# A change to a kernel

A Trainium2 kernel in raw Bass. Each change is traced through the code before it is run; then its result is given, and at the end why.

## The inputs

From the reference program:

~~~python
kernel_name = 'mk_gnn_resnorm_d4_gnn_r32_79ebe5'
~~~

The reference program's inputs, by name, type and shape:

~~~text
x: float32 [256, 768]
src: int32 [4352]
dst: int32 [4352]
L0_gnn_W1: float32 [768, 6144]
L0_gnn_a_src1: float32 [8, 768]
L0_gnn_a_dst1: float32 [8, 768]
L0_gnn_b1: float32 [6144]
L0_gnn_W2: float32 [6144, 768]
L0_gnn_a_src2: float32 [1, 768]
L0_gnn_a_dst2: float32 [1, 768]
L0_gnn_b2: float32 [768]
L1_gnn_W: float32 [768, 768]
L1_gnn_b: float32 [768]
L2_gnn_W1: float32 [768, 2048]
L2_gnn_att_src1: float32 [4, 512]
L2_gnn_att_dst1: float32 [4, 512]
L2_gnn_b1: float32 [2048]
L2_gnn_W2: float32 [2048, 768]
L2_gnn_att_src2: float32 [1, 768]
L2_gnn_att_dst2: float32 [1, 768]
L2_gnn_b2: float32 [768]
L3_gnn_W: float32 [64, 64]
L3_gnn_attn_l: float32 [1, 12, 64]
L3_gnn_attn_r: float32 [1, 12, 64]
L3_gnn_W_res: float32 [64, 64]
~~~

## The kernel

This version passes the check below. Parts that the changes do not touch are left out, as marked.

~~~python
from contextlib import ExitStack
import concourse.bass as bass
from concourse import mybir
F32 = mybir.dt.float32
F32R = mybir.dt.float32r
BF16 = mybir.dt.bfloat16
I32 = mybir.dt.int32
ALU = mybir.AluOpType
ACT = mybir.ActivationFunctionType
P = 128
BANK = 512
NEG_SLOPE = 0.2
# ... lines 13 to 15 left out
class GatLayer:
    def __init__(self, heads, width, att, head, pair, w1, w2, w2_used, w1_k, w2_k):
        self.heads, self.width = heads, width
        self.att, self.head, self.pair = att, head, pair
        self.w1, self.w2, self.w2_used = w1, w2, w2_used
        self.w1_k, self.w2_k = w1_k, w2_k
        self.blocks = width // P
        self.pairs = self.blocks // 2
def gnn_kernel(nc, x, src, dst,
# ... lines 25 to 28 left out
    N, D = x.shape
    T = N // P
    KD = D // P
    XP = KD // 2
    EC = src.shape[0] // P
    H0, C0 = l0_as1.shape
    H2, C2 = l2_as1.shape
    H3, C3 = l3_al.shape[1], l3_al.shape[2]
    assert T == 2 and KD % 2 == 0 and C0 == D and H3 * C3 == D and 2 * C3 == P and EC % 2 == 0
    KU = KD // 2
    UNIT = KU * D
    RING = T * D // N
    LEAD = EC % RING + RING
    L0 = GatLayer(H0, C0, att=0, head=0, pair=0, w1=0, w2=0, w2_used=0, w1_k=KU, w2_k=KU)
    L2 = GatLayer(H2, C2, att=H0 + 1, head=H0, pair=H0 * L0.pairs, w1=H0, w2=H0 + 1,
                  w2_used=2 * H0, w1_k=KU, w2_k=C2 // P // 2)
    HEAD_PIECES = {D: [(0, BANK), (BANK, D - BANK)], C2: [(0, C2)]}
    ACC_PIECES = [[(0, BANK), (BANK, D - BANK)], [(0, D - BANK), (D - BANK, BANK)]]
    with ExitStack() as ctx:
        def sb(name, shape, dt=F32):
            return ctx.enter_context(nc.sbuf_tensor(name, shape, dt))
        def sem(name):
            return ctx.enter_context(nc.semaphore(name))
        w_raw = sb("w_raw", [P, 4, UNIT])
        w_hi = sb("w_hi", [P, 4, UNIT], F32R)
        w_lo = sb("w_lo", [P, 4, UNIT], F32R)
        x_nat = sb("x_nat", [P, T, D])
        xb = sb("xb", [P, T, D])
        xt_hi = sb("xt_hi", [P, KD, N], F32R)
        xt_lo = sb("xt_lo", [P, KD, N], F32R)
        h_raw = sb("h_raw", [P, T, D])
        h_hi = sb("h_hi", [P, T, D], F32R)
        h_lo = sb("h_lo", [P, T, D], F32R)
        z = sb("z", [P, KD, N])
        z_pos = sb("z_pos", [P, 2, N])
        z_hi = sb("z_hi", [P, KD, N], F32R)
        z_lo = sb("z_lo", [P, KD, N], F32R)
        att_vec = sb("att_vec", [P, 2, D])
        product = sb("product", [P, 2, D], BF16)
        count = sb("count", [P, T, N])
        absent = sb("absent", [P, T, N])
        count_loop = sb("count_loop", [P, T, N])
        absent_loop = sb("absent_loop", [P, T, N])
        conv_t = sb("conv_t", [P, T, N])
# ... lines 73 to 75 left out
        logit = sb("logit", [P, T, N])
# ... lines 77 to 79 left out
        expd = sb("expd", [P, T, N])
        attn = sb("attn", [P, T, N])
        denom = sb("denom", [P, T])
        rdenom = sb("rdenom", [P, T])
        at_hi = sb("at_hi", [P, T, N], F32R)
        at_lo = sb("at_lo", [P, T, N], F32R)
# ... lines 86 to 97 left out
        zeros = sb("zeros", [P, P], F32R)
        iota_i = sb("iota_i", [P, N], I32)
        iota_b = sb("iota_b", [P, N], BF16)
        edge_i = sb("edge_i", [P, 2, EC], I32)
        edge_f = sb("edge_f", [P, 2, EC])
        degree = sb("degree", [P, T])
        dinv = sb("dinv", [P, T])
        w3 = sb("w3", [P, P])
        w3res = sb("w3res", [P, P])
        attn3_t = sb("attn3_t", [P, 2 * H3])
        w3_att = sb("w3_att", [P, KD, 4])
        onehot = h_raw[:, :, :].rearrange("p t d -> p (t d)").bitcast(BF16)[:, 0:RING * 2 * N]\
            .rearrange("p (c e n) -> p c e n", c=RING, e=2)
# ... lines 111 to 123 stand in the diff
        count_t = cut(T * N).rearrange("p (t n) -> p t n", t=T)
        exp3 = cut(2 * 2 * T * N).rearrange("p (b e t n) -> p b e t n", b=2, e=2, t=T)
        weight3 = cut(2 * T * N).rearrange("p (b t n) -> p b t n", b=2, t=T)
        discard3 = z[:, :, :].rearrange("p k n -> p (k n)").bitcast(BF16).rearrange("p (j n) -> p j n", n=N)
        sel3 = w_hi[0:2 * H3, 0, 0:H3 * P].rearrange("p (h n) -> p h n", h=H3)
        src_rows = w_hi[0:2 * H3, 1, 0:N]
        dst_rows = w_hi[0:2 * H3, 1, N:3 * N]
        src_parts = w_hi[:, 1, 3 * N:3 * N + T * 2 * H3].rearrange("p (t a h) -> p t a h", t=T, a=2)
        dst_parts = w_hi[:, 2, 0:T * 4 * H3].rearrange("p (t r a h) -> p t r a h", t=T, r=2, a=2)
        sel_col = sb("sel_col", [P, H3])
        score3 = sb("score3", [P, T, 2, H3])
        fifth3 = sb("fifth3", [P, T, 2, H3])
        top3 = sb("top3", [P, T, H3])
        neg_top3 = sb("neg_top3", [P, T, H3])
        neg_max3 = sb("neg_max3", [P, T, H3])
        shift3 = sb("shift3", [P, T, 2, H3])
        denom3 = sb("denom3", [P, T, H3])
        rdenom3 = sb("rdenom3", [P, T, H3])
        heads_ps = ctx.enter_context(nc.psum_tensor("heads_ps", [P, 4 * BANK], F32))
# ... lines 143 to 148 stand in the diff
        bias_landed = sem("bias_landed")
        vec_landed = sem("vec_landed")
        raw_landed = [sem(f"raw_landed{j}") for j in range(4)]
        split_hi = [sem(f"split_hi{j}") for j in range(4)]
        split_lo = [sem(f"split_lo{j}") for j in range(4)]
# ... lines 154 to 158 left out
        onehot_ready = sem("onehot_ready")
        onehot_used = sem("onehot_used")
        count_ready = sem("count_ready")
        degree_ready = sem("degree_ready")
        dinv_ready = sem("dinv_ready")
        conv_scaled = sem("conv_scaled")
        conv_turned = sem("conv_turned")
        conv_ready = sem("conv_ready")
        padded_turned = sem("padded_turned")
        padded_copied = sem("padded_copied")
        w3_scored = sem("w3_scored")
        w3_ready = sem("w3_ready")
# ... lines 171 to 174 left out
        h_done = sem("h_done")
# ... lines 176 to 196 left out
        z_ready = sem("z_ready")
        z_hi_ready = sem("z_hi_ready")
        z_lo_ready = sem("z_lo_ready")
        out_done = sem("out_done")
# ... lines 201 to 239 left out
        def pair_ps(ps, p):
            return ps[:, p * BANK:(p + 1) * BANK].rearrange("p (c n) -> p c n", c=2)
        def src_bank(p):
            return pair_ps(misc_ps, 0) if p == 0 else pair_ps(acc_ps, p % 3)
        def wide_ps(t, g):
            o = (2 * t + g) * BANK
            return heads_ps[:, o:o + KD // 2 * KC].rearrange("p (k n) -> p k n", k=KD // 2)
        def features_ps(t, g):
            return wide_ps(t, g)[:, :, 0:P].rearrange("p k (c n) -> p k c n", c=2)
        def sums_ps(t, g):
            o = (2 * t + g) * BANK
            return heads_ps[:, o:o + HG * (C3 + 1)].rearrange("p (h n) -> p h n", h=HG)
# ... lines 252 to 254 left out
        def _(sp):
            def load_first(L, w1, i):
                w = w1.rearrange("(k p) n -> p k n", p=P)
                for j in range(2):
                    if not (L is L0 and isinstance(i, int) and i == 0):
                        sp.wait_ge(split_lo[j], i + L.w1)
                    sp.dma_start(
                        w_raw[:, j, 0:L.w1_k * L.width].rearrange("p (k n) -> p k n", k=L.w1_k),
                        w[:, j * L.w1_k:(j + 1) * L.w1_k, bass.ds(i * L.width, L.width)],
                    ).then_inc(raw_landed[j], 16)
            def load_second(L, w2, i):
                w = w2.rearrange("(k p) n -> p k n", p=P)
                for j in range(2):
                    if not (L is L0 and isinstance(i, int) and i == 0):
                        sp.wait_ge(split_lo[2 + j], i + L.w2)
                    sp.dma_start(
                        w_raw[:, 2 + j, 0:L.w2_k * D].rearrange("p (k n) -> p k n", k=L.w2_k),
                        w[:, bass.ds(i * L.blocks + j * L.w2_k, L.w2_k), :],
                    ).then_inc(raw_landed[2 + j], 16)
            def load_vectors(L, a_src, a_dst, i):
                width = a_src.shape[1]
                if not (L is L0 and isinstance(i, int) and i == 0):
                    sp.wait_ge(scores_ready, i * 2 * T + 2 * T * L.att)
                for e, a in enumerate((a_src, a_dst)):
                    row = a[bass.ds(i, 1), :] if a.shape[0] > 1 else a[0:1, :]
                    sp.dma_start(att_vec[:, e, 0:width], row.broadcast_to([P, width]))\
                        .then_inc(vec_landed, 16)
            def load_vectors2(L, a_src, a_dst):
                sp.wait_ge(scores_ready, 2 * T * (L.att + L.heads))
                for e, a in enumerate((a_src, a_dst)):
                    sp.dma_start(att_vec[:, e, :], a[0:1, :].broadcast_to([P, D])).then_inc(vec_landed, 16)
# ... lines 286 to 296 left out
            sp.dma_start(padded[0:nb0, 0, :], l0_b1.rearrange("(a p) -> a p", p=P)).then_inc(padded_landed, 16)
            sp.dma_start(padded[0:nb2, 1, :], l2_b1.rearrange("(a p) -> a p", p=P)).then_inc(padded_landed, 16)
            for c in range(2):
                sp.dma_start(padded[0:C3, 2, c * C3:(c + 1) * C3], l3_w).then_inc(padded_landed, 16)
                sp.dma_start(padded[0:C3, 3, c * C3:(c + 1) * C3], l3_wres).then_inc(padded_landed, 16)
            sp.dma_start(padded[0:H3, 4, 0:C3], l3_al[0, :, :]).then_inc(padded_landed, 16)
            sp.dma_start(padded[H3:2 * H3, 4, 0:C3], l3_ar[0, :, :]).then_inc(padded_landed, 16)
# ... lines 304 to 307 left out
            with sp.Fori(1, L0.heads - 1) as i:
# ... lines 309 to 311 left out
            load_vectors(L0, l0_as1, l0_ad1, H0 - 1)
            load_first(L2, l2_w1, 0)
            load_second(L0, l0_w2, H0 - 1)
            load_vectors2(L0, l0_as2, l0_ad2)
            w = l1_w.rearrange("(k p) n -> p k n", p=P)
            for j in range(2):
                sp.wait_ge(split_lo[2 + j], H0)
                sp.dma_start(w_raw[:, 2 + j, :].rearrange("p (k n) -> p k n", k=KU),
                             w[:, j * KU:(j + 1) * KU, :]).then_inc(raw_landed[2 + j], 16)
# ... lines 321 to 325 left out
            with sp.Fori(1, L2.heads - 1) as i:
# ... lines 327 to 337 left out
        def _(act):
            act.dma_start(edge_i[:, 1, :], src.rearrange("(p c) -> p c", p=P)).then_inc(edges_landed, 16)
            def split_slot(j, use, size):
                act.wait_ge(raw_landed[j], 16 * use + 16)
                act.activation(w_hi[:, j, 0:size], w_raw[:, j, 0:size], ACT.Copy).then_inc(split_hi[j], 1)
            def first_slots(L, i):
                for j in range(2):
                    if not (L is L0 and isinstance(i, int) and i == 0):
                        act.wait_ge(h_done, T * (L.head + i))
                    split_slot(j, i + L.w1, L.w1_k * L.width)
            def second_slot(L, i, j):
                if L is L2 and isinstance(i, int) and i == 0:
                    act.wait_ge(out_done, T * 2)
                elif not (isinstance(i, int) and i == 0):
                    act.wait_ge(w2_used, i * 2 + (L.w2_used - 2 + j + 1))
                split_slot(2 + j, i + L.w2, L.w2_k * D)
            def xt_high(e):
                for p in range(XP):
                    act.wait_ge(xt_turned, XP * e + p + 1)
                    act.activation(xt_hi[:, 2 * p:2 * p + 2, :], pair_ps(acc_ps, p), ACT.Copy)\
# ... lines 358 to 363 left out
            def head(L, i, next_first):
                a = i + L.att
                first = L is L0 and isinstance(i, int) and i == 0
                last = isinstance(i, int) and i == L.heads - 1
                for t in range(T):
                    act.wait_ge(h_done, (i + L.head) * T + t + 1)
                    if t == 0 and not first:
                        act.wait_ge(h_lo_ready, i + L.head)
                    act.activation(h_raw[:, t, 0:L.width], heads_ps[:, 2 * t * BANK:2 * t * BANK + L.width],
                                   ACT.Copy).then_inc(h_copied, 1)
# ... lines 374 to 379 stand in the diff
                second_slot(L, i, 0)
                act.wait_ge(attn_turned, a + 1)
                act.activation(at_hi[:, :, :].rearrange("p s n -> p (s n)"), misc_ps[:, :], ACT.Copy)\
                    .then_inc(at_hi_ready, 1)
# ... lines 384 to 386 left out
                def elu_half(p):
                    g = i * L.pairs + (L.pair + p)
                    act.wait_ge(agg_done, g + 1)
                    if not first:
                        act.wait_ge(z_lo_ready, i * L.pairs + (L.pair + p + 1 - L.pairs))
                    for c in range(2):
                        k = 2 * p + c
                        act.activation(z[:, k, :], pair_ps(heads_ps, AGG_BANK[p])[:, c, :], ACT.Exp,
                                       bias=bias_now[:, 0, k:k + 1]).then_inc(elu_exp, 1)
                def z_high(p):
                    act.wait_ge(z_ready, i * L.pairs + (L.pair + p + 1))
                    act.activation(z_hi[:, 2 * p:2 * p + 2, :], z[:, 2 * p:2 * p + 2, :], ACT.Copy)\
                        .then_inc(z_hi_ready, 1)
                for p in range(L.pairs):
# ... lines 401 to 403 left out
                z_high(L.pairs - 1)
                if not last:
                    second_slot(L, i, 1)
            def second_attention(L, next_slots):
                a = L.att + L.heads
                act.wait_ge(h_lo_ready, L.head + L.heads)
                for t in range(T):
                    act.wait_ge(w2_used, t + (L.w2_used + 2 * L.heads - 1))
                    act.activation(h_raw[:, t, :], acc_ps[:, t * D:(t + 1) * D], ACT.Copy)\
                        .then_inc(h_copied, 1)
                for j in next_slots:
                    split_slot(j, H0, UNIT)
                exps(a)
                act.wait_ge(attn_turned, a + 1)
                act.activation(at_f32.rearrange("p s n -> p (s n)"), misc_ps[:, :], ACT.Copy)\
# ... lines 419 to 429 stand in the diff
            head(L0, L0.heads - 1, (L2, 0))
            second_attention(L0, [2, 3])
            xt_high(1)
            xt_high(2)
            head(L2, 0, (L2, 1))
            with act.Fori(1, L2.heads - 1) as i:
# ... lines 436 to 439 left out
            act.activation(count_t[:, :, :].rearrange("p t n -> p (t n)"), misc_ps[:, :], ACT.Copy)\
                .then_inc(count_t_ready, 1)
            for p in range(XP):
                act.wait_ge(xt_turned, XP * 3 + p + 1)
                act.activation(xt3[:, 2 * p:2 * p + 2, :], pair_ps(acc_ps, p), ACT.Copy).then_inc(xt3_ready, 1)
            act.wait_ge(src_turned, 1)
            act.activation(src_rows, misc_ps[0:2 * H3, 0:N], ACT.Copy).then_inc(src_rows_ready, 1)
            act.wait_ge(res3_done, 1)
            for t in range(T):
                act.activation(xb[:, t, :], acc_ps[:, t * D:(t + 1) * D], ACT.Copy).then_inc(res3_ready, 1)
            for t in range(T):
                for g in range(2):
                    act.activation(ft3[:, t, g * HG:(g + 1) * HG, 0:C3], features_ps(t, g), ACT.Copy)\
                        .then_inc(ft3_ready, 1)
            act.wait_ge(dst_turned, 1)
            act.activation(dst_rows, misc_ps[0:2 * H3, :], ACT.Copy).then_inc(dst_rows_ready, 1)
            for h in range(H3):
# ... lines 457 to 459 left out
                for s in range(T):
                    for e, by_src in enumerate((score3, fifth3)):
                        ins = act.activation(exp3[:, h % 2, e, s, :], pair_ps(acc_ps, h % 3)[:, e, :], ACT.Exp,
# ... lines 463 to 465 left out
        def _(pool):
            pool.memset(z[:, :, :], 0.0).then_inc(padded_zeroed, 1)
            pool.iota(iota_i[:, :], pattern=[[1, N]], base=0, channel_multiplier=0).then_inc(iota_ready, 1)
            pool.memset(ident[:, :], 0.0).then_inc(consts_zeroed, 1)
            pool.memset(ones[:, :], 1.0)
            pool.memset(zeros[:, :].bitcast(F32), 0.0)
            pool.memset(w3[:, :], 0.0)
            pool.memset(w3res[:, :], 0.0)
            pool.memset(w3_att[:, :, :], 0.0)
# ... lines 475 to 478 left out
            def low_slot(j, use, size):
                pool.wait_ge(split_hi[j], use + 1)
                pool.tensor_tensor(w_lo[:, j, 0:size], w_raw[:, j, 0:size], w_hi[:, j, 0:size].bitcast(F32),
                                   ALU.subtract).then_inc(split_lo[j], 1)
            def head(L, i, next_first):
                last = isinstance(i, int) and i == L.heads - 1
                if last:
                    low_slot(3, i + L.w2, L.w2_k * D)
                else:
                    Ln, n = next_first
                    low_slot(1, n + Ln.w1, Ln.w1_k * Ln.width)
                for p in range(L.pairs):
                    pool.wait_ge(z_hi_ready, i * L.pairs + (L.pair + p + 1))
                    ks = slice(2 * p, 2 * p + 2)
                    pool.tensor_tensor(z_lo[:, ks, :], z[:, ks, :], z_hi[:, ks, :].bitcast(F32),
                                       ALU.subtract).then_inc(z_lo_ready, 1)
                if not last:
                    low_slot(3, i + L.w2, L.w2_k * D)
                elif next_first is not None:
                    Ln, n = next_first
                    low_slot(1, n + Ln.w1, Ln.w1_k * Ln.width)
# ... lines 500 to 514 left out
            low_slot(0, 0, UNIT)
            pool.wait_ge(degree_ready, 1)
            pool.tensor_tensor(dinv[:, :], degree[:, :], minus_half[:, :], ALU.pow).then_inc(dinv_ready, 1)
# ... lines 518 to 520 left out
            with pool.Fori(1, L0.heads - 1) as i:
                head(L0, i, (L0, i + 1))
            head(L0, L0.heads - 1, (L2, 0))
            low_slot(3, H0, UNIT)
# ... lines 525 to 529 left out
            with pool.Fori(1, L2.heads - 1) as i:
# ... lines 531 to 533 left out
            pool.tensor_copy(w3_wide[:, :, 0:P], w3[:, :].rearrange("p (a n) -> p a n", a=1).broadcast_to([P, KD, P]))
            pool.tensor_copy(w3_wide[:, :, P:KC], w3_att[:, :, :]).then_inc(w3_widened, 1)
            pool.memset(ft3[:, :, :, C3:C3 + 1], 1.0)
            pool.tensor_tensor(sel_col[0:2 * H3, :], ident[0:2 * H3, 0:H3], ident[0:2 * H3, H3:2 * H3], ALU.add)\
                .then_inc(sel_col_ready, 1)
            pool.wait_ge(sel_col_ready, 1)
            pool.tensor_copy(sel3, sel_col[0:2 * H3, :].rearrange("p (h a) -> p h a", a=1)
                             .broadcast_to([2 * H3, H3, P])).then_inc(sel_ready, 1)
# ... lines 542 to 544 left out
        def _(dve):
            def low_slot(j, use, size):
                dve.wait_ge(split_hi[j], use + 1)
                dve.tensor_tensor(w_lo[:, j, 0:size], w_raw[:, j, 0:size], w_hi[:, j, 0:size].bitcast(F32),
                                  ALU.subtract).then_inc(split_lo[j], 1)
            def xt_low(e):
                for p in range(XP):
                    dve.wait_ge(xt_hi_ready, XP * e + p + 1)
                    ks = slice(2 * p, 2 * p + 2)
                    dve.tensor_tensor(xt_lo[:, ks, :], pair_ps(acc_ps, p), xt_hi[:, ks, :].bitcast(F32),
                                      ALU.subtract).then_inc(xt_lo_ready, 1)
            def attention(a, width, masks, low_h):
                counts, missing = masks
                dve.wait_ge(vec_landed, a * 32 + 32)
                for t in range(T):
                    dve.wait_ge(h_copied, a * T + t + 1)
                    for e, score in enumerate((score_src, score_dst)):
                        if t:
                            dve.wait_ge(scores_ready, a * 2 * T + e + 1)
                        dve.tensor_tensor_reduce(product[:, e, 0:width], h_raw[:, t, 0:width],
                                                 att_vec[:, e, 0:width], 1.0, 0.0, ALU.mult, ALU.add,
# ... lines 566 to 570 left out
                if low_h is not None:
# ... lines 572 to 574 left out
                for d in range(T):
                    ins = dve.tensor_tensor_reduce(logit[:, d, :], misc_ps[:, 0:N], missing[:, d, :], 1.0, -3e38,
# ... lines 577 to 587 left out
                    .then_inc(logit_ready, 1)
                for d in range(T):
                    dve.wait_ge(exp_ready, a * T + d + 1)
                    ins = dve.tensor_tensor_reduce(attn[:, d, :], expd[:, d, :], counts[:, d, :], 1.0, ATT_EPS,
                                                   ALU.mult, ALU.add, denom[:, d:d + 1])
# ... lines 593 to 598 stand in the diff
                nb = 0 if L is L0 else L0.heads * L0.blocks
                dve.tensor_copy(bias_now[:, :, 0:L.blocks], bias_col[:, :, bass.ds(i * L.blocks + nb, L.blocks)])\
                    .then_inc(bias_now_ready, 1)
                def low_h():
                    for t in range(T):
                        dve.wait_ge(h_hi_ready, (i + L.head) * T + t + 1)
                        if t == T - 1:
                            dve.wait_ge(scores_spread, a + 1)
# ... lines 607 to 612 stand in the diff
                    ins = dve.tensor_scalar(attn[:, d, :], attn[:, d, :], rdenom[:, d:d + 1], None, ALU.mult)
                ins.then_inc(attn_ready, 1)
                dve.wait_ge(at_hi_ready, i + (L.head + 1))
                dve.tensor_tensor(at_lo[:, :, :].rearrange("p s n -> p (s n)"), misc_ps[:, :],
                                  at_hi[:, :, :].rearrange("p s n -> p (s n)").bitcast(F32), ALU.subtract)\
                    .then_inc(at_lo_ready, 1)
                last = isinstance(i, int) and i == L.heads - 1
                if last:
                    low_slot(2, i + L.w2, L.w2_k * D)
                else:
                    Ln, n = next_first
                    low_slot(0, n + Ln.w1, Ln.w1_k * Ln.width)
                for p in range(L.pairs):
                    dve.wait_ge(elu_exp, i * (2 * L.pairs) + 2 * (L.pair + p + 1))
                    if p:
                        dve.wait_ge(z_ready, i * L.pairs + (L.pair + p))
                    for c in range(2):
                        k = 2 * p + c
                        ins = dve.tensor_scalar(z_pos[:, c, :], pair_ps(heads_ps, AGG_BANK[p])[:, c, :],
                                                bias_now[:, 1, k:k + 1], bias_now[:, 2, k:k + 1], ALU.max, ALU.add)
                    ins.then_inc(elu_pos, 1)
                    dve.wait_ge(elu_pos, i * L.pairs + (L.pair + p + 1))
                    ks = slice(2 * p, 2 * p + 2)
                    dve.scalar_tensor_tensor(z[:, ks, :], z[:, ks, :], 1.0, z_pos[:, :, :], ALU.min, ALU.add)\
                        .then_inc(z_ready, 1)
                if not last:
                    low_slot(2, i + L.w2, L.w2_k * D)
                elif next_first is not None:
                    Ln, n = next_first
                    low_slot(0, n + Ln.w1, Ln.w1_k * Ln.width)
            def layer_norm(l, sum_tile):
                for t in range(T):
                    if l < 3:
                        dve.wait_ge(out_done, T * l + t + 1)
                    sum_tile(t).then_inc(y_ready, 1)
                    dve.wait_ge(y_ready, T * l + t + 1)
                    for c in range(2):
                        ins = dve.bn_stats(stats[:, t, c, :], y[:, t, c * (D // 2):(c + 1) * (D // 2)])
# ... lines 651 to 653 left out
                        .then_inc(var_ready, 1)
                for t in range(T):
                    dve.wait_ge(rstd_ready, T * l + t + 1)
                    dve.tensor_scalar(x_nat[:, t, :], y[:, t, :], mean_var[:, t, 0:1], rstd[:, t:t + 1],
# ... lines 658 to 663 stand in the diff
                    return dve.scalar_tensor_tensor(y[:, t, :], heads_ps[:, 2 * t * BANK:2 * t * BANK + D],
                                                    rdenom[:, t:t + 1], xb[:, t, :], ALU.mult, ALU.add)
                layer_norm(l, attended)
            dve.wait_ge(iota_ready, 1)
# ... lines 668 to 671 left out
            def onehots(c, b):
                for e in range(2):
                    ins = dve.tensor_scalar(onehot[:, b, e, :], iota_b[:, :], edge_f[:, e, bass.ds(c, 1)], None,
                                            ALU.is_equal)
                ins.then_inc(onehot_ready, 1)
            for c in range(LEAD):
# ... lines 678 to 689 stand in the diff
            dve.wait_ge(consts_ready, 1)
            dve.tensor_copy(count_loop[:, :, :], count[:, :, :]).then_inc(count_ready, 1)
            dve.wait_ge(count_ready, 2)
            for t in range(T):
# ... lines 694 to 699 left out
            dve.tensor_scalar(absent[:, :, :], count[:, :, :], 0.0, MASKED, ALU.is_equal, ALU.mult)
# ... lines 701 to 703 left out
            dve.tensor_copy(attn3_t[:, :], acc_ps[:, BANK:BANK + 2 * H3])
            dve.tensor_copy(bias_col[:, 0, 0:nb0], acc_ps[:, 0:nb0])
            dve.tensor_copy(bias_col[:, 0, nb0:NB], acc_ps[:, P:P + NB - nb0])
            for c in range(2):
                q = slice(c * C3, (c + 1) * C3)
                dve.tensor_copy(w3[q, q], acc_ps[q, 2 * P:2 * P + C3])
                ins = dve.tensor_copy(w3res[q, q], acc_ps[q, 3 * P:3 * P + C3])
            ins.then_inc(padded_copied, 1)
            dve.wait_ge(dinv_ready, 1)
            for t in range(T):
                ins = dve.tensor_scalar(attn[:, t, :], count_loop[:, t, :], dinv[:, t:t + 1], None, ALU.mult)
            ins.then_inc(conv_scaled, 1)
# ... lines 716 to 734 stand in the diff
            layer_norm(1, lambda t: dve.tensor_tensor(y[:, t, :], heads_ps[:, 2 * t * BANK:2 * t * BANK + D],
                                                      xb[:, t, :], ALU.add))
            xt_low(2)
            head(L2, 0, looped, (L2, 1))
            with dve.Fori(1, L2.heads - 1) as i:
# ... lines 740 to 742 left out
            for t in range(T):
                dve.wait_ge(ft3_done, t + 1)
                for g in range(2):
                    scored = wide_ps(t, g)[:, :, P:KC].rearrange("p k (e c) -> p e k c", e=2)
                    ins = dve.tensor_copy(score3[:, t, :, g * HG:(g + 1) * HG]
                                          .rearrange("p e (k c) -> p e k c", c=2), scored)
# ... lines 749 to 756 left out
            for p in range(H3 // 2):
# ... lines 758 to 760 left out
                ps = src_bank(p)
                for c in range(2):
                    for d in range(T):
                        ins = dve.tensor_tensor_reduce(discard3[:, (4 * p + 2 * c + d) % 12, :], ps[:, c, :],
# ... lines 765 to 767 left out
            dve.wait_ge(masked3, H3 // 2)
# ... lines 769 to 782 left out
            def normalise3(g):
                dve.wait_ge(agg3_done, HG * (g + 1))
                hs = slice(g * HG, (g + 1) * HG)
                for t in range(T):
                    ins = dve.tensor_scalar(denom3[:, t, hs], sums_ps(t, g)[:, :, C3], ATT_EPS, None, ALU.max)
# ... lines 788 to 791 left out
                for t in range(T):
                    for j in range(HG):
                        h = g * HG + j
                        ins = dve.scalar_tensor_tensor(y[:, t, h * C3:(h + 1) * C3], sums_ps(t, g)[:, j, 0:C3],
                                                       rdenom3[:, t, h:h + 1], xb[:, t, h * C3:(h + 1) * C3],
# ... lines 797 to 799 left out
            for h in range(H3):
# ... lines 801 to 817 left out
        def _(pe):
            def product_d(slots, width, use, per_slot):
                for t in range(T):
                    for k in range(KD):
                        j = slots + k // per_slot
                        o = (k % per_slot) * width
                        if t == 0 and k % per_slot == 0:
                            pe.wait_ge(split_lo[j], use + 1)
                        tile_k = slice(t * P, (t + 1) * P)
                        for x_part, w_parts in ((xt_hi, (w_hi, w_lo)), (xt_lo, (w_hi,))):
                            for w_part in w_parts:
                                for at, size in HEAD_PIECES[width]:
                                    ins = pe.matmul(heads_ps[:, 2 * t * BANK + at:2 * t * BANK + at + size],
# ... lines 831 to 837 stand in the diff
                    j = 2 + k // L.w2_k
                    o = (k % L.w2_k) * D
                    if k % 2 == 0:
                        pe.wait_ge(z_hi_ready, i * L.pairs + (L.pair + k // 2 + 1))
                    if k % L.w2_k == 0:
                        pe.wait_ge(split_lo[j], i + (L.w2 + 1))
                    for t in range(T):
                        for w_part in (w_hi, w_lo):
                            for at, size in ACC_PIECES[t]:
                                pe.matmul(acc_ps[:, t * D + at:t * D + at + size],
                                          z_hi[:, k, t * P:(t + 1) * P], w_part[:, j, o + at:o + at + size],
                                          start=False, stop=False, skip_group_check=True)
                for t in range(T):
                    for at, size in ACC_PIECES[t]:
                        for k in range(L.blocks):
                            j = 2 + k // L.w2_k
                            o = (k % L.w2_k) * D
                            if t == 0 and at == 0 and k % 2 == 0:
                                pe.wait_ge(z_lo_ready, i * L.pairs + (L.pair + k // 2 + 1))
                            ins = pe.matmul(acc_ps[:, t * D + at:t * D + at + size],
                                            z_lo[:, k, t * P:(t + 1) * P], w_hi[:, j, o + at:o + at + size],
                                            start=False, stop=False, skip_group_check=True)
                        if (t, at) in ((1, 0), (1, D - BANK)):
                            ins.then_inc(w2_used, 1)
            def product_z(L, i, ks):
                for k in ks:
                    j = 2 + k // L.w2_k
                    o = (k % L.w2_k) * D
                    if k % 2 == 0:
                        pe.wait_ge(z_lo_ready, i * L.pairs + (L.pair + k // 2 + 1))
                    if k % L.w2_k == 0:
                        pe.wait_ge(split_lo[j], i + (L.w2 + 1))
                    for t in range(T):
                        for z_part, w_parts in ((z_hi, (w_hi, w_lo)), (z_lo, (w_hi,))):
                            for w_part in w_parts:
                                for at, size in ACC_PIECES[t]:
                                    ins = pe.matmul(acc_ps[:, t * D + at:t * D + at + size],
                                                    z_part[:, k, t * P:(t + 1) * P],
                                                    w_part[:, j, o + at:o + at + size],
                                                    start=False, stop=False, skip_group_check=True)
                    if k % L.w2_k == L.w2_k - 1:
                        ins.then_inc(w2_used, 1)
            def spread_scores(a):
                pe.wait_ge(diag_ready, a + 1)
                pe.matmul(misc_ps[:, 0:N], ones[:, :], score_diag[:, :, :].rearrange("p t n -> p (t n)"),
                          start=True, stop=True).then_inc(scores_spread, 1)
            def turn_attention(a, ready, value):
                pe.wait_ge(ready, value)
                for s in range(T):
                    for d in range(T):
# ... lines 888 to 929 stand in the diff
                    product_z(L, i - 1, range(L.blocks - 1, L.blocks))
                pe.wait_ge(h_lo_ready, i + (L.head + 1))
                pe.wait_ge(at_lo_ready, i + (L.head + 1))
                for p in range(L.pairs):
                    for c in range(2):
                        block_k = slice((2 * p + c) * P, (2 * p + c + 1) * P)
                        for s in range(T):
                            for h_part, a_part in ((h_hi, at_hi), (h_hi, at_lo), (h_lo, at_hi)):
                                ins = pe.matmul(pair_ps(heads_ps, AGG_BANK[p])[:, c, :], h_part[:, s, block_k],
                                                a_part[:, s, :], start=(s == 0 and a_part is at_hi and h_part is h_hi),
                                                stop=(s == T - 1 and h_part is h_lo))
                    ins.then_inc(agg_done, 1)
            def clear_sums():
                for b in range(3):
                    pe.matmul(acc_ps[:, b * BANK:(b + 1) * BANK], zeros[:, :],
                              xt_hi[:, 0:2, :].rearrange("p k n -> p (k n)"), start=True, stop=False,
# ... lines 946 to 952 stand in the diff
                    for s in range(T):
                        for at, size in HEAD_PIECES[D]:
                            ins = pe.matmul(heads_ps[:, 2 * t * BANK + at:2 * t * BANK + at + size],
                                            at_f32[:, s, t * P:(t + 1) * P], h_raw[:, s, at:at + size],
                                            start=(s == 0), stop=(s == T - 1))
                    ins.then_inc(out_done, 1)
            def turn_x():
                for p in range(XP):
                    for c in range(2):
                        k = 2 * p + c
                        for t in range(T):
# ... lines 964 to 982 stand in the diff
            pe.wait_ge(xt_lo_ready, XP)
            head(L0, 0)
            with pe.Fori(1, L0.heads) as i:
# ... lines 986 to 991 stand in the diff
                    k = 2 * p + c
                    for s in range(T):
                        ins = pe.matmul(pair_ps(acc_ps, p)[:, c, :], x_nat[:, s, k * P:(k + 1) * P],
# ... lines 995 to 1006 stand in the diff
            product_z_last(L2)
            second_attention(L2, 2)
            for s in range(T):
                for d in range(T):
# ... lines 1011 to 1016 stand in the diff
            pe.wait_ge(w3_widened, 1)
            for t in range(T):
                for k in range(KD):
                    ins = pe.matmul(wide_ps(t, k // (KD // 2))[:, k % (KD // 2), :],
                                    xt3[:, k, t * P:(t + 1) * P], w3_wide[:, k, :], start=True, stop=True)
                ins.then_inc(ft3_done, 1)
            for t in range(T):
                for k in range(KD):
                    o = t * D + k * P
                    ins = pe.matmul(acc_ps[:, o:o + P], xt3[:, k, t * P:(t + 1) * P], w3res[:, :],
# ... lines 1027 to 1030 left out
            for t in range(T):
                ins = pe.transpose(misc_ps[0:2 * H3, t * P:(t + 1) * P],
# ... lines 1033 to 1036 left out
            for p in range(H3 // 2):
                if p == 1:
                    pe.wait_ge(res3_ready, T)
                if p >= 4:
                    pe.wait_ge(masked3, p - 2)
# ... lines 1042 to 1047 stand in the diff
                    o = r * N + t * P
                    ins = pe.transpose(misc_ps[0:2 * H3, o:o + P],
                                       dst_parts[:, t, r, :, :].bitcast(F32).rearrange("p a h -> p (a h)"), ident[:, :])
            ins.then_inc(dst_turned, 1)
            pe.wait_ge(dst_rows_ready, 1)
            pe.wait_ge(ft3_ready, T * 2)
            def spread3(h):
                if h >= 3:
                    pe.wait_ge(exp3_ready, h - 2)
                pe.matmul(acc_ps[:, h % 3 * BANK:(h % 3 + 1) * BANK], sel3[:, h, :], dst_rows,
# ... lines 1058 to 1065 left out
            for h in range(H3 + 2):
                if h < H3:
# ... lines 1068 to 1090 left out
~~~

## The check

Each version is built for the chip and then run in the instruction-level simulator with its race detector on. The run must end, and the outputs must be finite and agree with the reference within bounds. A version can fail by a data race, a semaphore race, a deadlock, NaN or inf, wrong values, a read of memory that it has not written, or a refusal by the build. The simulator fills memory that was never written with NaN and refuses most reads of bytes that still belong to an earlier tile.

## Change 1, to the kernel above

~~~diff
--- before.py
+++ after.py
@@ -111,13 +111,11 @@
         padded = z[:, :, :].rearrange("p k n -> p (k n)")[:, 0:5 * P].rearrange("p (a n) -> p a n", a=5)
         HG = H3 // 2
         KC = P + 4
-        room = iter(range(4 * UNIT))
         whole = w_raw[:, :, :].rearrange("p a n -> p (a n)")
+        taken = [0]
         def cut(size):
-            at = next(room)
-            for _ in range(size - 1):
-                next(room)
-            return whole[:, at:at + size]
+            taken[0] += size
+            return whole[:, taken[0] - size:taken[0]]
         xt3 = cut(KD * N).rearrange("p (k n) -> p k n", k=KD)
         w3_wide = cut(KD * KC).rearrange("p (k n) -> p k n", k=KD)
         ft3 = cut(T * H3 * (C3 + 1)).rearrange("p (t h c) -> p t h c", t=T, h=H3)
@@ -143,6 +141,7 @@
         acc_ps = ctx.enter_context(nc.psum_tensor("acc_ps", [P, 3 * BANK], F32))
         misc_ps = ctx.enter_context(nc.psum_tensor("misc_ps", [P, BANK], F32))
         AGG_BANK = [0, 2, 3]
+        WARM_SCORES, WARM_SOFTMAX, WARM_NORM, WARM_SHIFTS = 24, 14, 14, 12
         x_landed = sem("x_landed")
         edges_landed = sem("edges_landed")
         padded_landed = sem("padded_landed")
@@ -374,6 +373,12 @@
                     act.wait_ge(h_copied, a * T + t + 1)
                     act.activation(h_hi[:, t, 0:L.width], h_raw[:, t, 0:L.width], ACT.Copy)\
                         .then_inc(h_hi_ready, 1)
+                if first:
+                    act.wait_ge(conv_turned, 1)
+                    act.wait_ge(dinv_ready, 1)
+                    for s in range(T):
+                        act.activation(conv_t[:, s, :], pair_ps(misc_ps, 0)[:, s, :], ACT.Copy,
+                                       scale=dinv[:, s:s + 1]).then_inc(conv_ready, 1)
                 if next_first is not None:
                     first_slots(*next_first)
                 exps(a)
@@ -419,11 +424,6 @@
                     .then_inc(at_f32_ready, 1)
             xt_high(0)
             first_slots(L0, 0)
-            act.wait_ge(conv_turned, 1)
-            act.wait_ge(dinv_ready, 1)
-            for s in range(T):
-                act.activation(conv_t[:, s, :], pair_ps(misc_ps, 0)[:, s, :], ACT.Copy,
-                               scale=dinv[:, s:s + 1]).then_inc(conv_ready, 1)
             head(L0, 0, (L0, 1))
             with act.Fori(1, L0.heads - 1) as i:
                 head(L0, i, (L0, i + 1))
@@ -593,6 +593,13 @@
                 ins.then_inc(exp_counted, 1)
                 dve.wait_ge(exp_counted, a + 1)
                 dve.reciprocal(rdenom[:, :], denom[:, :]).then_inc(rdenom_ready, 1)
+            def collect_w3():
+                dve.wait_ge(w3_scored, 1)
+                for c in range(2):
+                    q = slice(c * C3, (c + 1) * C3)
+                    scored = acc_ps[q, BANK + 2 * P:BANK + 2 * P + 2 * H3].rearrange("p (e k c) -> p k e c", e=2, c=2)
+                    ins = dve.tensor_copy(w3_att[q, :, c:c + 3:2], scored[:, :, :, c])
+                ins.then_inc(w3_ready, 1)
             def head(L, i, masks, next_first):
                 a = i + L.att
                 first = L is L0 and isinstance(i, int) and i == 0
@@ -607,6 +614,8 @@
                         ins = dve.tensor_tensor(h_lo[:, t, 0:L.width], h_raw[:, t, 0:L.width],
                                                 h_hi[:, t, 0:L.width].bitcast(F32), ALU.subtract)
                     ins.then_inc(h_lo_ready, 1)
+                    if first:
+                        collect_w3()
                 attention(a, L.width, masks, low_h)
                 dve.wait_ge(rdenom_ready, a + 1)
                 for d in range(T):
@@ -658,6 +667,8 @@
                                       ALU.subtract, ALU.mult).then_inc(x_ready, 1)
             def second_attention(L, l, masks):
                 attention(L.att + L.heads, D, masks, None)
+                if L is L0:
+                    low_slot(2, H0, UNIT)
                 dve.wait_ge(rdenom_ready, L.att + L.heads + 1)
                 dve.wait_ge(xb_ready, T * (l + 1))
                 def attended(t):
@@ -678,12 +689,15 @@
                 if c >= RING:
                     dve.wait_ge(onehot_used, c - RING + 1)
                 onehots(c, c % RING)
-            with dve.Fori(0, (EC - LEAD) // RING) as g:
+            with dve.Fori(0, (EC - LEAD) // RING - 1) as g:
                 for b in range(RING):
                     dve.wait_ge(onehot_used, g * RING + (LEAD + b - RING + 1))
                     onehots(g * RING + (LEAD + b), (LEAD + b) % RING)
             xt_low(0)
             low_slot(1, 0, UNIT)
+            for c in range(EC - RING, EC):
+                dve.wait_ge(onehot_used, c - RING + 1)
+                onehots(c, c % RING)
             dve.wait_ge(onehot_used, EC)
             dve.tensor_copy(count[:, :, :].rearrange("p t n -> p (t n)"), misc_ps[:, :]).then_inc(count_ready, 1)
             dve.wait_ge(count_ready, 1)
@@ -716,19 +730,12 @@
             dve.wait_ge(padded_copied, 1)
             dve.tensor_scalar(bias_col[:, 1, :], bias_col[:, 0, :], -1.0, None, ALU.mult)
             dve.tensor_scalar(bias_col[:, 2, :], bias_col[:, 0, :], -1.0, None, ALU.add).then_inc(padded_copied, 1)
-            dve.wait_ge(w3_scored, 1)
-            for c in range(2):
-                q = slice(c * C3, (c + 1) * C3)
-                scored = acc_ps[q, BANK + 2 * P:BANK + 2 * P + 2 * H3].rearrange("p (e k c) -> p k e c", e=2, c=2)
-                ins = dve.tensor_copy(w3_att[q, :, c:c + 3:2], scored[:, :, :, c])
-            ins.then_inc(w3_ready, 1)
             dve.wait_ge(padded_copied, 2)
             plain, looped = (count, absent), (count_loop, absent_loop)
             head(L0, 0, plain, (L0, 1))
             with dve.Fori(1, L0.heads - 1) as i:
                 head(L0, i, plain, (L0, i + 1))
             head(L0, L0.heads - 1, plain, (L2, 0))
-            low_slot(2, H0, UNIT)
             second_attention(L0, 0, plain)
             xt_low(1)
             dve.wait_ge(xb_ready, T * 2)
@@ -831,7 +838,8 @@
                                                     x_part[:, k, tile_k], w_part[:, j, o + at:o + at + size],
                                                     start=(k == 0 and x_part is xt_hi and w_part is w_hi),
                                                     stop=(k == KD - 1 and x_part is xt_lo))
-                    yield ins
+                        if k % per_slot == per_slot - 1:
+                            yield t, k == KD - 1, ins
             def product_z_last(L):
                 i = L.heads - 1
                 for k in range(L.blocks):
@@ -888,42 +896,60 @@
                         o = s * N + d * P
                         ins = pe.transpose(misc_ps[:, o:o + P], attn[:, d, s * P:(s + 1) * P], ident[:, :])
                 ins.then_inc(attn_turned, 1)
-            def turn_conv():
+            def turn_padded():
                 pe.wait_ge(padded_landed, 16 * 8)
                 for n in range(5):
                     ins = pe.transpose(acc_ps[:, n * P:(n + 1) * P], padded[:, n, :], ident[:, :])
                 ins.then_inc(padded_turned, 1)
+            def turn_conv():
+                pe.wait_ge(padded_copied, 1)
+                pe.matmul(acc_ps[:, BANK + 2 * P:BANK + 2 * P + 2 * H3], padded[:, 2, :], attn3_t[:, :],
+                          start=True, stop=True).then_inc(w3_scored, 1)
                 pe.wait_ge(conv_scaled, 1)
                 for s in range(T):
                     for d in range(T):
                         o = s * N + d * P
                         ins = pe.transpose(misc_ps[:, o:o + P], attn[:, d, s * P:(s + 1) * P], ident[:, :])
                 ins.then_inc(conv_turned, 1)
-            def score_w3():
-                pe.wait_ge(padded_copied, 1)
-                pe.matmul(acc_ps[:, BANK + 2 * P:BANK + 2 * P + 2 * H3], padded[:, 2, :], attn3_t[:, :],
-                          start=True, stop=True).then_inc(w3_scored, 1)
-                pe.wait_ge(w3_ready, 1)
-                pe.wait_ge(conv_ready, T)
+            def count_chunk(b, start, stop):
+                for t in range(T):
+                    ins = pe.matmul(misc_ps[:, t * N:(t + 1) * N], onehot[:, b, 0, t * P:(t + 1) * P],
+                                    onehot[:, b, 1, :], start=start and t == 0, stop=stop and t == T - 1,
+                                    skip_group_check=True)
+                ins.then_inc(onehot_used, 1)
+            def keep_warm(ps, count):
+                for _ in range(count):
+                    pe.matmul(ps, zeros[:, :], xt_hi[:, 0:2, :].rearrange("p k n -> p (k n)"),
+                              start=True, stop=True)
             def head(L, i):
                 a = i + L.att
                 first = L is L0 and isinstance(i, int) and i == 0
                 fresh = isinstance(i, int) and i == 0
                 if not fresh:
                     pe.wait_ge(z_ready, i * L.pairs + (L.pair + 1 - L.pairs))
-                for t, ins in enumerate(product_d(0, L.width, i + L.w1, L.w1_k)):
-                    ins.then_inc(h_done, 1)
-                    if t == 0 and not fresh:
-                        pe.wait_ge(z_ready, i * L.pairs + L.pair)
-                    if t == 0 and first:
-                        turn_conv()
+                for t, tile_done, ins in product_d(0, L.width, i + L.w1, L.w1_k):
+                    if tile_done:
+                        ins.then_inc(h_done, 1)
+                        if t == 0 and not fresh:
+                            pe.wait_ge(z_ready, i * L.pairs + L.pair)
+                        if t == 0 and first:
+                            for c in range(EC - RING, EC):
+                                pe.wait_ge(onehot_ready, c + 1)
+                                count_chunk(c % RING, False, False)
+                    elif t == 0 and first:
+                        turn_padded()
                 if first:
-                    score_w3()
-                    clear_sums()
+                    turn_conv()
                 if not fresh:
                     product_z(L, i - 1, range(0, 2))
+                if first:
+                    pe.wait_ge(conv_ready, T)
                 spread_scores(a)
-                if not fresh:
+                if fresh:
+                    if first:
+                        pe.wait_ge(w3_ready, 1)
+                    clear_sums()
+                else:
                     product_z(L, i - 1, range(2, L.blocks - 1))
                 turn_attention(a, attn_ready, i + (L.head + 1))
                 if not fresh:
@@ -946,7 +972,9 @@
                               skip_group_check=True)
             def second_attention(L, l):
                 a = L.att + L.heads
+                keep_warm(heads_ps[:, 0:BANK], WARM_SCORES)
                 spread_scores(a)
+                keep_warm(heads_ps[:, 0:BANK], WARM_SOFTMAX)
                 turn_attention(a, exp_counted, a + 1)
                 pe.wait_ge(at_f32_ready, l // 2 + 1)
                 for t in range(T):
@@ -964,19 +992,13 @@
                             ins = pe.transpose(pair_ps(acc_ps, p)[:, c, t * P:(t + 1) * P],
                                                x_nat[:, t, k * P:(k + 1) * P], ident[:, :])
                     ins.then_inc(xt_turned, 1)
-            def count_chunk(b, start, stop):
-                for t in range(T):
-                    ins = pe.matmul(misc_ps[:, t * N:(t + 1) * N], onehot[:, b, 0, t * P:(t + 1) * P],
-                                    onehot[:, b, 1, :], start=start and t == 0, stop=stop and t == T - 1,
-                                    skip_group_check=True)
-                ins.then_inc(onehot_used, 1)
             for c in range(LEAD):
                 pe.wait_ge(onehot_ready, c + 1)
                 count_chunk(c % RING, c == 0, False)
             pe.wait_ge(x_landed, 16)
             pe.wait_ge(consts_ready, 1)
             turn_x()
-            with pe.Fori(0, (EC - LEAD) // RING) as g:
+            with pe.Fori(0, (EC - LEAD) // RING - 1) as g:
                 for b in range(RING):
                     pe.wait_ge(onehot_ready, g * RING + (LEAD + b + 1))
                     count_chunk((LEAD + b) % RING, False, False)
@@ -986,6 +1008,7 @@
                 head(L0, i)
             product_z_last(L0)
             second_attention(L0, 0)
+            keep_warm(misc_ps[:, :], WARM_NORM)
             pe.wait_ge(x_ready, T)
             for p in range(XP):
                 for c in range(2):
@@ -995,12 +1018,13 @@
                                         conv_t[:, s, :], start=(s == 0), stop=(s == T - 1))
                 ins.then_inc(xt_turned, 1)
             pe.wait_ge(xt_lo_ready, XP * 2)
-            for ins in product_d(2, D, H0, KU):
-                ins.then_inc(out_done, 1)
+            for t, tile_done, ins in product_d(2, D, H0, KU):
+                if tile_done:
+                    ins.then_inc(out_done, 1)
+            keep_warm(misc_ps[:, :], WARM_NORM)
             pe.wait_ge(x_ready, T * 2)
             turn_x()
             pe.wait_ge(xt_lo_ready, XP * 3)
-            clear_sums()
             head(L2, 0)
             with pe.Fori(1, L2.heads) as i:
                 head(L2, i)
@@ -1011,6 +1035,7 @@
                     o = s * N + d * P
                     ins = pe.transpose(misc_ps[:, o:o + P], count[:, d, s * P:(s + 1) * P], ident[:, :])
             ins.then_inc(count_turned, 1)
+            keep_warm(acc_ps[:, 0:BANK], WARM_NORM)
             pe.wait_ge(x_ready, T * 3)
             turn_x()
             pe.wait_ge(xt3_ready, XP)
@@ -1042,6 +1067,7 @@
                 for c in range(2):
                     ins = pe.matmul(src_bank(p)[:, c, :], sel3[:, 2 * p + c, :], src_rows, start=True, stop=True)
                 ins.then_inc(src_spread, 1)
+            keep_warm(misc_ps[:, :], WARM_SHIFTS)
             pe.wait_ge(dst_split, 2)
             for r in range(2):
                 for t in range(T):
~~~

### Trace

1. Hunks in order.
 - `cut` carves `whole` with a running counter instead of an iterator.
 - WARM_* constants (24, 14, 14, 12) are added.
 - ACT: the `conv_turned`/`dinv_ready` waits and the `conv_t` writes move from before `head(L0, 0)` to inside it, after the h_raw and h_hi copies.
 - DVE: `collect_w3` is moved into `low_h` of the first head; `low_slot(2, H0, UNIT)` moves inside `second_attention`; the last RING one-hots move after `xt_low(0)` and `low_slot(1, 0, UNIT)`; the loop gets one trip fewer.
 - PE: `product_d` yields after each weight slot; `turn_padded` runs after the first slot; the last RING `count_chunk` calls run after token tile 0 of head 0; `turn_conv` absorbs the w3 score; `clear_sums` moves after `spread_scores` and into `head(L2, 0)`.
 - PE: `keep_warm` matmuls go to heads_ps bank 0, misc_ps and acc_ps bank 0.

2. Sizes. acc_ps has 3*512 = 1536 columns, holding T*D, so D = 768, KD = 6, KU = 3, XP = 3, N = 256, H3 = 12. RING = 2*768//256 = 6, and LEAD = EC % 6 + 6.

3. `cut`: the first call returns [0:size] and the next begins at size, as with the iterator. The only loss is the iterator's end-of-room exception; the offsets are identical.

4. Do the one-hot counts still cover every edge chunk? EC - LEAD is a multiple of 6. The loop covers LEAD to EC-7, and the tail covers EC-6 to EC-1. Buffer number: LEAD+b is congruent to EC+b mod 6, and the tail uses c % 6 on both engines. The counts match: `onehot_used` reaches EC. The last matmul has stop=False, as in the loop before.

5. Does the tail deadlock? On DVE, chunk EC-1 needs `onehot_used` >= EC-6, which the PE loop supplies before the head. PE in the head needs `split_lo[1]` for k=3, and DVE issues `low_slot(1, 0, UNIT)` before the tail. PE then waits `onehot_ready` EC-5..EC, which DVE gives next. No cycle.

6. Where do the one-hots live? `onehot = h_raw[...].bitcast(BF16)[:, 0:RING * 2 * N]`, 6*2*256 bf16 elements = 6144 bytes per partition. h_raw holds 2*768*4 = 6144 bytes, so the ring is all of h_raw. Buffers 0 to 2 are h_raw[:, 0, :]; buffers 3 to 5 are h_raw[:, 1, :].

7. Who writes h_raw first, and behind what? ACT in head(L0, 0), t=0: `act.wait_ge(h_done, (i + L.head) * T + t + 1)`, which is h_done >= 1. The h_lo_ready wait is skipped because `first` is true. It then writes `h_raw[:, t, 0:L.width]` with width C0 = 768, which is the whole of buffers 0, 1 and 2.

8. When does h_done reach 1? On PE, `if tile_done: ins.then_inc(h_done, 1)` attaches it to the last matmul of tile 0. Only afterwards come `for c in range(EC - RING, EC): pe.wait_ge(onehot_ready, c + 1); count_chunk(c % RING, False, False)`. These six chunks read all six ring buffers, so the increment releases ACT before those reads.

9. Does another wait hold ACT? The removed block listed `act.wait_ge(conv_turned, 1)` and `dinv_ready` before the head. Formerly conv_turned followed conv_scaled, hence the DVE count copy, hence `onehot_used` = EC: it closed the reuse. The new ACT order is `xt_high(0)`, `first_slots(L0, 0)`, `head(L0, 0, (L0, 1))`. `first_slots` waits only raw_landed for this case, and xt_high waits only xt_turned. Neither covers the tail chunks. The moved wait on conv_turned is now after the h_raw writes.

10. By hand: PE finishes k=5 of t=0, h_done = 1; ACT starts copying heads_ps columns 0..767 into h_raw[:, 0, :]. PE at the same time issues chunk EC-6 and following, two matmuls each, reading `onehot[:, b, 0, ...]` and `onehot[:, b, 1, :]`. Three of the six buffers are in the written half. DVE writes of those one-hots are also unordered with the ACT write: `onehot_ready` is waited by PE alone, after h_done. At t=1 ACT waits h_done >= 2, whose matmul follows the six chunks on PE, and matmuls complete in program order, so the second half is protected. The first half is not.

11. Could the tail be ordered through split_lo? DVE finishes `low_slot(1, 0, UNIT)` before PE's k=3, but the tail one-hots come after it. That wait orders nothing about them. The finding stands.

12. acc_ps in the first head: `turn_padded` overwrites banks 0 and 1 after `xt_lo_ready` >= 3, so the ACT and DVE reads of the transposes are complete. The w3 score at columns 768..791 waits padded_copied >= 1. `clear_sums` waits w3_ready, closing the DVE read.

13. `collect_w3` deadlock? DVE needs scores_spread 1 in `low_h`; PE gives it after conv_ready >= 2, which ACT gives after conv_turned and dinv_ready. ACT has by then done h_copied and h_hi, needing only h_done. PE's w3_ready wait follows spread_scores. No cycle.

14. keep_warm on heads bank 0: the last ELU readers precede z_hi_ready, which `product_z_last` awaits for every pair. Misc after `second_attention`: at_f32_ready covers the ACT read. Misc before dst transposes: `masked3` >= 3 at p=5 covers the p=0 reader. Acc bank 0 near the end was copied to h_raw by ACT before the scores. The xt_hi operand is rewritten only after a later xt_turned. The operands are those `clear_sums` already uses: 512 columns, one bank.

15. `low_slot(2, H0, UNIT)`: ACT splits slots 2 and 3 before `exps(a)`, so split_hi is available and DVE proceeds. head(L2, 0) clears acc_ps after xt_lo_ready 9, which covers its readers.

16. Weighing: semaphores balance and the warm-up writes are covered. The h_raw reuse is unordered on every schedule: ACT's first copy against PE reads and DVE writes of ring buffers 0 to 2. If the timing overlaps, counts could also become garbage, but the race detector should meet the unordered SBUF access first. A data race is forecast.

Verdict before the run: it fails with a data race (chance of passing: 4 in 100).

### Result

The version produced NaN or inf.

~~~text
NonfiniteError: h_raw has 32 nan elements, 0.1953125%
~~~

## Trying a fix

Step 10 of the trace found this fault. The message's `h_raw` with 32 NaN in 0.1953125% means 16384 elements, 128 by 128: one `onehot[:, b, 0, t * P:(t + 1) * P]` operand. The repair must hold ACT's first copy until `onehot_used` reaches EC.

~~~diff
--- before.py
+++ after.py
@@ -367,4 +367,6 @@
                 for t in range(T):
                     act.wait_ge(h_done, (i + L.head) * T + t + 1)
+                    if t == 0 and first:
+                        act.wait_ge(onehot_used, EC)
                     if t == 0 and not first:
                         act.wait_ge(h_lo_ready, i + L.head)
~~~

The last `onehot_used` increment follows every tail matmul on PE, and each of those waited for DVE's `onehot_ready`, so reads and writes of the ring precede ACT's copy. EC is the final count. No cycle appears: DVE's tail needs only `split_hi[1]`, which ACT gives in `first_slots`, and earlier chunks. A second fault in the moved `conv_t`, w3 or warm-up code could still show, but the printed waits seem to cover them. Chance of passing: 88 in 100.

The patched version passed the check.

The run confirms that the added wait removes the NaN; the patched version was not run on a chip. It cures the reuse and keeps every hunk, giving up only the overlap of the first tile's copy with the tail chunks. The added wait need not name `onehot_used`: moving the `conv_turned` wait above the copies also orders them. "needs only `split_hi[1]`" omits `xt_hi_ready`, which `xt_low(0)` awaits; ACT gives it earlier, in `xt_high(0)`.

## Why change 1 failed

The deciding rule comes from the code: a wait on a producer's count covers only the work before that increment, and these reads now stand after it. Before the change, ACT's wait on `conv_turned` stood ahead of the first copy and protected the ring. A chip could be harmed too (not run), because the Trainium skill's architecture page says engines run in parallel and synchronize only through semaphores. The edge counts could be corrupted.

The trace in hindsight. Steps 6 to 11 hold. The error is in step 16: "the race detector should meet the unordered SBUF access first". That assumed an order between two checks without working out what PE would read. Low halves of fp32 words hold nearly arbitrary bits, and 254 of 65536 bf16 patterns are NaN. If the bits are near uniform, the 8192 low halves in an operand of 16384 elements give about 31.75, so some NaN was almost sure. The trace stopped at "counts could also become garbage" and never took up the `bitcast(BF16)` it had quoted. The printed code shows that an overwritten one-hot can decode as NaN at the read; it does not show which check of the simulator reports first, so a data race remained a fair description of the fault but not of the report.

The trace named no second fault, and the patched version's pass showed none.

To carry over. When work on a buffer that aliases another is moved past a semaphore increment, or a wait is moved below the alias's next writer, check that this writer still waits for that work's last read and last write. If the alias has another dtype, also work out what the old reader would decode, since NaN may be reported instead of a race.
